# A change to a kernel

A Trainium2 kernel in Tile for eight cores. Each change is traced through the code before it is run; then its result is given, and at the end why.

## The inputs

From the reference program:

~~~python
kernel_name = 'mk_adaln_d1_jaxref_r8_f7d8bc'
~~~

The reference program's inputs, by name, type and shape, before any split over the cores:

~~~text
L0_attn_x: bfloat16 [16, 512, 128]
L0_attn_Win: bfloat16 [128, 256]
L0_attn_bin_: bfloat16 [256]
L0_attn_Bp: bfloat16 [256, 16]
L0_attn_Cp: bfloat16 [16, 256]
L0_attn_Dp: bfloat16 [256]
L0_attn_Wout: bfloat16 [256, 128]
L0_attn_bout: bfloat16 [128]
L0_ffn_Wr: bfloat16 [128, 8]
L0_ffn_br: bfloat16 [8]
L0_ffn_W1: bfloat16 [8, 128, 512]
L0_ffn_b1: bfloat16 [8, 512]
L0_ffn_g1: bfloat16 [8, 512]
L0_ffn_be1: bfloat16 [8, 512]
L0_ffn_W2: bfloat16 [8, 512, 128]
L0_ffn_b2: bfloat16 [8, 128]
L0_ffn_g2: bfloat16 [8, 128]
L0_ffn_be2: bfloat16 [8, 128]
L0_c: bfloat16 [16, 128]
L0_wmod: bfloat16 [128, 768]
~~~

## The kernel

This version passes the check below.

~~~python
from concourse import mybir
import concourse.bass as bass
from concourse.libnrt import PhysicalAddress, get_dma_mask_from_physical
ACT = mybir.ActivationFunctionType
ALU = mybir.AluOpType
AX = mybir.AxisListType
ET = mybir.EngineType
BF = mybir.dt.bfloat16
F32 = mybir.dt.float32
U32 = mybir.dt.uint32
EPS = 1e-5
def input_shard_spec():
    cores = ("core_a", "core_b", "hbm")
    return {"L0_attn_x": (cores, None, None), "L0_c": (cores, None)}
def pump(g, n=1):
    for _ in range(n):
        next(g, None)
def kernel(tc, ins, outs):
    nc = tc.nc
    out = outs[0]
    x = ins["L0_attn_x"]
    with (
        nc.allow_non_contiguous_dma(reason="small parameter vectors"),
        tc.sbuf_pool(name="const", bufs=1) as cp,
        tc.sbuf_pool(name="work", bufs=2) as wp,
        tc.sbuf_pool(name="hp", bufs=3) as hp,
        tc.psum_pool(name="psz", bufs=3) as pz,
        tc.psum_pool(name="pst", bufs=1) as pt,
        tc.psum_pool(name="psq", bufs=2) as pq,
        tc.manual_schedule(engines={ET.PE, ET.DVE, ET.Activation, ET.Pool, ET.SP}),
    ):
        def zt(name="z", dt=F32):
            return pz.tile([128, 512], dt, name=name, tag="z")
        x_sb = cp.tile([128, 2, 4, 128], BF, name="x_sb")
        xv = x.rearrange("b (p t) d -> p b t d", t=4)
        c_sb = cp.tile([2, 128], BF, name="c_sb")
        wmod = cp.tile([128, 768], BF, name="wmod")
        win = cp.tile([128, 256], BF, name="win")
        wout = cp.tile([128, 2, 128], BF, name="wout")
        pv = cp.tile([128, 2, 2], BF, name="pv")
        bp = cp.tile([128, 2, 16], BF, name="bp")
        cpt = cp.tile([16, 256], BF, name="cpt")
        bout = cp.tile([1, 128], BF, name="bout")
        wr = cp.tile([128, 8], BF, name="wr")
        br = cp.tile([1, 8], BF, name="br")
        vec = cp.tile([128, 3, 8, 4], BF, name="vec")
        w1 = cp.tile([128, 8, 512], BF, name="w1")
        w2 = cp.tile([128, 8, 4, 128], BF, name="w2")
        ebv = cp.tile([8, 3, 128], BF, name="ebv")
        ident = cp.tile([128, 128], BF, name="ident")
        ones = cp.tile([128, 512], BF, name="ones")
        dec = cp.tile([128, 512], F32, name="dec")
        iota8 = cp.tile([128, 8], F32, name="iota8")
        nhalf = cp.tile([128, 8], F32, name="nhalf")
        w2g = cp.tile([128, 8, 4, 130], BF, name="w2g")
        def ldw(e0, n):
            nc.sync.dma_start(out=w1[:, e0 : e0 + n], in_=ins["L0_ffn_W1"][e0 : e0 + n].rearrange("e d f -> d e f"))
            nc.sync.dma_start(
                out=w2[:, e0 : e0 + n], in_=ins["L0_ffn_W2"][e0 : e0 + n].rearrange("e (p c) d -> p e c d", c=4)
            )
        nc.sync.dma_start(out=x_sb[:, 0], in_=xv[:, 0])
        nc.scalar.dma_start(out=c_sb[:], in_=ins["L0_c"][:, :])
        nc.vector.memset(ident[:], 1.0)
        nc.vector.memset(ones[:], 1.0)
        nc.vector.memset(nhalf[:], -0.5)
        nc.gpsimd.affine_select(out=ident[:], in_=ident[:], pattern=[[-1, 128]], compare_op=ALU.is_equal, fill=0.0, base=0, channel_multiplier=1)
        nc.scalar.dma_start(out=wmod[:], in_=ins["L0_wmod"][:, :])
        nc.sync.dma_start(out=x_sb[:, 1], in_=xv[:, 1])
        nc.gpsimd.dma_start(out=pv[:, 0], in_=ins["L0_attn_bin_"].rearrange("(j p) -> p j", p=128))
        nc.sync.dma_start(out=win[:], in_=ins["L0_attn_Win"][:, :])
        nc.gpsimd.dma_start(out=pv[:, 1], in_=ins["L0_attn_Dp"].rearrange("(j p) -> p j", p=128))
        nc.sync.dma_start(out=bp[:], in_=ins["L0_attn_Bp"].rearrange("(j p) s -> p j s", p=128))
        nc.gpsimd.dma_start(out=cpt[:], in_=ins["L0_attn_Cp"][:, :])
        nc.sync.dma_start(out=wout[:], in_=ins["L0_attn_Wout"].rearrange("(j p) d -> p j d", p=128))
        nc.sync.dma_start(out=bout[:], in_=ins["L0_attn_bout"].rearrange("(a d) -> a d", a=1))
        nc.gpsimd.memset(dec[:], 0.9)
        nc.gpsimd.memset(w2g[:, :, :, 128:130], 1.0)
        nc.gpsimd.iota(iota8[:], pattern=[[1, 8]], base=0, channel_multiplier=0, allow_small_or_imprecise_dtypes=True)
        ldw(0, 1)
        for i, n in enumerate(("L0_ffn_b1", "L0_ffn_g1", "L0_ffn_be1")):
            nc.sync.dma_start(out=vec[:, i], in_=ins[n].rearrange("e (p c) -> p e c", c=4))
        nc.sync.dma_start(out=wr[:], in_=ins["L0_ffn_Wr"][:, :])
        nc.sync.dma_start(out=br[:], in_=ins["L0_ffn_br"].rearrange("(a d) -> a d", a=1))
        ldw(1, 1)
        ldw(2, 2)
        ldw(4, 2)
        ldw(6, 2)
        for i, n in enumerate(("L0_ffn_b2", "L0_ffn_g2", "L0_ffn_be2")):
            nc.sync.dma_start(out=ebv[:, i], in_=ins[n][:, :])
        sil = cp.tile([128, 2], F32, name="sil")
        sp = cp.tile([128, 3, 2], BF, name="sp")
        rem = cp.tile([128, 2, 2], F32, name="rem")
        mod = cp.tile([128, 4, 2], F32, name="mod")
        sgn = cp.tile([128, 2, 2, 128], F32, name="sgn")
        gab = cp.tile([128, 2, 2, 128], F32, name="gab")
        wws = cp.tile([128, 2, 2, 128], BF, name="wws")
        gat = cp.tile([128, 2, 2, 128], BF, name="gat")
        pvf = cp.tile([128, 2, 2], F32, name="pvf")
        bc = cp.tile([128, 2, 16], F32, name="bc")
        wsc = cp.tile([128, 2], F32, name="wsc")
        wsk = cp.tile([128, 2, 2, 2, 128], BF, name="wsk")
        gbo = cp.tile([1, 2, 4, 128], BF, name="gbo")
        vecf = cp.tile([128, 3, 8, 4], F32, name="vecf")
        oc = cp.tile([128, 8, 8], BF, name="oc")
        bd = cp.tile([128, 4, 8, 8], BF, name="bd")
        tab = cp.tile([8, 2, 512], BF, name="tab")
        mg = pq.tile([128, 2, 512], F32, name="mg", tag="Q")
        xpp = pq.tile([128, 2, 512], F32, name="xpp", tag="Q")
        def clampgate(i):
            g = mg[:, 1, i * 256 : i * 256 + 256]
            f = lambda a: a[:, i].rearrange("p b d -> p (b d)")
            nc.vector.tensor_scalar(f(sgn), g, 0.0, 0.5, ALU.is_ge, ALU.subtract)
            nc.vector.scalar_tensor_tensor(f(gab), f(sgn), 4.0, g, ALU.mult, ALU.mult)
            nc.vector.scalar_tensor_tensor(f(gat), f(gab), 0.5, f(sgn), ALU.max, ALU.mult)
        def mod_gen():
            ct = pt.tile([128, 512], BF, name="ct", tag="T")
            nc.tensor.transpose(ct[:, 0:2], c_sb[:], ident[0:2, 0:2])
            nc.scalar.activation(sil[:], ct[:, 0:2], ACT.Silu)
            yield
            nc.vector.tensor_copy(sp[:, 0], sil[:])
            nc.vector.tensor_tensor(rem[:, 0], sil[:], sp[:, 0], ALU.subtract)
            nc.vector.tensor_copy(sp[:, 1], rem[:, 0])
            nc.vector.tensor_tensor(rem[:, 1], rem[:, 0], sp[:, 1], ALU.subtract)
            nc.vector.tensor_copy(sp[:, 2], rem[:, 1])
            for i, j in enumerate((0, 1, 3, 4)):
                for k in range(3):
                    nc.tensor.matmul(mg[:, 0, 2 * i : 2 * i + 2], wmod[:, j * 128 : j * 128 + 128], sp[:, k], start=k == 0, stop=k == 2)
            for i, j in enumerate((2, 5)):
                for b in range(2):
                    for k in range(3):
                        nc.tensor.matmul(
                            mg[:, 1, (2 * i + b) * 128 : (2 * i + b) * 128 + 128],
                            sp[:, k, b : b + 1].to_broadcast([128, 128]),
                            wmod[:, j * 128 : j * 128 + 128],
                            start=k == 0,
                            stop=k == 2,
                        )
            yield
            m_v = mg[:, 0, 0:8].rearrange("p (i b) -> p i b", b=2)
            nc.vector.tensor_copy(mod[:, 0::2], m_v[:, 0::2])
            nc.vector.tensor_scalar(mod[:, 1::2], m_v[:, 1::2], 1.0, None, ALU.add)
            clampgate(0)
            yield
            ct2 = pt.tile([128, 512], BF, name="ct2", tag="T")
            for j in range(2):
                nc.tensor.transpose(ct2[:, j * 16 : j * 16 + 16], cpt[:, j * 128 : j * 128 + 128], ident[0:16, 0:16])
            nc.vector.tensor_copy(pvf[:], pv[:])
            nc.vector.tensor_tensor(bc[:], bp[:], ct2[:, 0:32].rearrange("p (j s) -> p j s", j=2), ALU.mult)
            nc.vector.tensor_reduce(wsc[:], bc[:], AX.X, ALU.add)
            yield
            for i in range(2):
                sc = wsc if i == 0 else pvf[:, 1]
                for j in range(2):
                    nc.gpsimd.tensor_scalar(wws[:, i, j], wout[:, j], sc[:, j : j + 1], None, ALU.mult)
            for b in range(2):
                nc.vector.tensor_tensor(wsk[:, b].rearrange("p i j d -> p (i j) d"), wws[:].rearrange("p i j d -> p (i j) d"), gat[:, 0, b].unsqueeze(1).broadcast_to([128, 4, 128]), ALU.mult)
                if b == 0:
                    yield
            for b in range(2):
                nc.vector.tensor_tensor(gbo[:, b], bout[:].unsqueeze(1).broadcast_to([1, 4, 128]), gat[0:1, 0, b].unsqueeze(1).broadcast_to([1, 4, 128]), ALU.mult)
            yield
        def prep_vec():
            nc.gpsimd.tensor_copy(vecf[:], vec[:])
        def scale_w2(e, eng):
            for c in range(4):
                if eng == "act":
                    nc.scalar.activation(w2g[:, e, c, 0:128], w2[:, e, c], ACT.Copy, scale=vecf[:, 1, e, c : c + 1])
                else:
                    eng.tensor_scalar(w2g[:, e, c, 0:128], w2[:, e, c], vecf[:, 1, e, c : c + 1], None, ALU.mult)
        def tables_gen():
            nc.gpsimd.memset(oc[:], 0.0)
            nc.gpsimd.memset(bd[:], 0.0)
            for e in range(8):
                nc.gpsimd.memset(oc[:, e, e : e + 1], 1.0)
                nc.gpsimd.tensor_copy(bd[:, :, e, e], vec[:, 2, e])
            yield
            tp = pt.tile([128, 512], F32, name="tp_tab", tag="T")
            for e in range(8):
                for c in range(4):
                    nc.tensor.matmul(tp[0:8, 128:256], bd[:, c, e], w2[:, e, c], start=e == 0 and c == 0, stop=e == 7 and c == 3)
                yield
            for e in range(8):
                for c in range(4):
                    nc.tensor.matmul(tp[0:8, 0:128], oc[:, e], w2g[:, e, c, 0:128], start=e == 0 and c == 0, stop=e == 7 and c == 3)
                yield
            for b in range(2):
                nc.vector.tensor_copy(tab[:, b, 0:128], tp[0:8, 0:128])
                nc.vector.tensor_tensor(tab[:, b, 128:256], tp[0:8, 128:256], ebv[:, 0], ALU.add)
            for b in range(2):
                nc.vector.tensor_tensor(tab[:, b, 256:384], ebv[:, 1], gat[0:8, 1, b], ALU.mult)
                nc.vector.tensor_tensor(tab[:, b, 384:512], ebv[:, 2], gat[0:8, 1, b], ALU.mult)
        mine = cp.tile([128, 2, 4, 128], BF, name="mine")
        every = cp.tile([128, 2, 8, 4, 128], BF, name="every")
        def rsqrt(out_ap, var_ap, n):
            ve = wp.tile([128, 8], F32, name="ve")
            nc.vector.tensor_scalar(ve[:, :n], var_ap, EPS, None, ALU.add)
            nc.gpsimd.tensor_tensor(out_ap, ve[:, :n], nhalf[:, :n], ALU.pow)
        def ln_gen(src, xsrc, dst, b, name, i):
            mv = wp.tile([128, 4, 2], F32, name=name + "mv")
            st = wp.tile([128, 4, 6], F32, name=name + "st")
            for t in range(4):
                nc.vector.bn_stats(st[:, t], src[:, t])
            for t in range(4):
                nc.vector.bn_aggr(mv[:, t], st[:, t])
            rs = wp.tile([128, 4], F32, name=name + "rs")
            rsqrt(rs[:], mv[:, :, 1], 4)
            yield
            xn = wp.tile([128, 4, 128], BF, name=name + "xn")
            tp = zt(name=name + "tp", dt=BF)
            for t in range(4):
                nc.vector.tensor_scalar(xn[:, t], xsrc[:, t], mv[:, t, 0:1], rs[:, t : t + 1], ALU.subtract, ALU.mult)
                nc.tensor.transpose(tp[:, t * 128 : t * 128 + 128], xn[:, t], ident[:])
            yield
            nc.vector.tensor_scalar(dst[:], tp[:], mod[:, 2 * i + 1, b : b + 1], mod[:, 2 * i, b : b + 1], ALU.mult, ALU.add)
        def phase1(b, R):
            hT = wp.tile([128, 512], BF, name="hT")
            yield from ln_gen(x_sb[:, b], x_sb[:, b], hT, b, "l1", 0)
            yield
            xi = wp.tile([128, 2, 512], BF, name="xi")
            for j in range(2):
                u = zt(name="u")
                nc.tensor.matmul(u[:], win[:, j * 128 : j * 128 + 128], hT[:], start=True, stop=True)
                nc.scalar.activation(xi[:, j], u[:], ACT.Silu, bias=pvf[:, 0, j : j + 1])
            yield
            xp = xpp[:, b]
            nc.tensor.matmul(xp, ident[:], x_sb[:, b].rearrange("p t d -> p (t d)"), start=True, stop=False)
            nc.tensor.matmul(xp, ones[0:1, 0:128], gbo[:, b].rearrange("a t d -> a (t d)"), start=False, stop=False)
            si = zt(name="si")
            siv = si[:].rearrange("d (p t) -> d p t", t=4)
            for j in range(2):
                nc.tensor.matmul(siv, wsk[:, b, 0, j], xi[:, j].rearrange("i (t p) -> i p t", t=4), start=j == 0, stop=j == 1)
            z1 = wp.tile([128, 512], BF, name="z1")
            nc.vector.tensor_tensor_scan(z1[:], dec[:], si[:], 0.0, ALU.mult, ALU.add)
            for t in range(4):
                for j in range(2):
                    nc.tensor.matmul(xp[:, t * 128 : t * 128 + 128], xi[:, j, t * 128 : t * 128 + 128], wsk[:, b, 1, j], start=False, stop=False)
            yield
            z1v = z1[:].rearrange("d (p t) -> d t p", t=4)
            for t in range(4):
                nc.tensor.matmul(xp[:, t * 128 : t * 128 + 128], z1v[:, t], ident[:], start=False, stop=t == 3)
            x1 = wp.tile([128, 4, 128], F32, name="x1")
            nc.scalar.copy(x1[:].rearrange("p t d -> p (t d)"), xp)
            x2T = wp.tile([128, 512], BF, name="x2T")
            yield from ln_gen(xp.rearrange("p (t d) -> p t d", t=4), x1, x2T, b, "l2", 1)
            R.update(x1=x1, x2T=x2T)
            yield
            lg = zt(name="lg")
            for t in range(4):
                nc.tensor.matmul(lg[:, t * 8 : t * 8 + 8], x2T[:, t * 128 : t * 128 + 128], wr[:], start=True, stop=False)
                nc.tensor.matmul(lg[:, t * 8 : t * 8 + 8], ones[0:1, 0:128], br[:], start=False, stop=True)
            R["lg"] = lg
        def routing(b, R):
            lg = R["lg"]
            ls = wp.tile([128, 4, 8], F32, name="ls")
            nc.vector.tensor_copy(ls[:].rearrange("p t e -> p (t e)"), lg[:, 0:32])
            mx = wp.tile([128, 4, 8], F32, name="mx")
            mi = wp.tile([128, 4, 8], U32, name="mi")
            for t in range(4):
                nc.vector.max(mx[:, t], ls[:, t])
            for t in range(4):
                nc.vector.max_index(mi[:, t], mx[:, t], ls[:, t])
            ix = wp.tile([128, 4, 2], F32, name="ix")
            nc.vector.tensor_copy(ix[:], mi[:, :, 0:2])
            df = wp.tile([128, 4], F32, name="df")
            nc.vector.tensor_tensor(df[:], mx[:, :, 0], mx[:, :, 1], ALU.subtract)
            ab = wp.tile([128, 2, 4], F32, name="ab")
            nc.vector.tensor_tensor(ab[:, 0], ix[:, :, 0], ix[:, :, 1], ALU.min)
            nc.vector.tensor_tensor(ab[:, 1], ix[:, :, 0], ix[:, :, 1], ALU.max)
            sw = wp.tile([128, 4], F32, name="sw")
            nc.vector.tensor_tensor(sw[:], ix[:, :, 0], ix[:, :, 1], ALU.is_lt)
            oh = wp.tile([128, 2, 4, 8], F32, name="oh")
            nc.vector.tensor_tensor(
                oh[:].rearrange("p k t e -> p (k t) e"),
                ab[:].rearrange("p k t -> p (k t)").unsqueeze(2).broadcast_to([128, 8, 8]),
                iota8[:].unsqueeze(1).broadcast_to([128, 8, 8]),
                ALU.is_equal,
            )
            nc.vector.scalar_tensor_tensor(df[:], sw[:], 0.5, df[:], ALU.subtract, ALU.mult)
            gt = wp.tile([128, 2, 4], F32, name="gt")
            nc.scalar.activation(gt[:, 0], df[:], ACT.Tanh)
            R.update(oh=oh, gt=gt)
        def gates_gen(R):
            oh, gt = R["oh"], R["gt"]
            nc.vector.tensor_scalar(gt[:, 1], gt[:, 0], -0.5, 0.5, ALU.mult, ALU.add)
            nc.vector.tensor_scalar(gt[:, 0], gt[:, 0], 0.5, 0.5, ALU.mult, ALU.add)
            ohb = wp.tile([128, 3, 4, 8], BF, name="ohb")
            nc.vector.tensor_copy(ohb[:, 0:2], oh[:])
            gm2 = wp.tile([128, 2, 4, 8], F32, name="gm2")
            nc.vector.tensor_tensor(
                gm2[:].rearrange("p k t e -> p (k t) e"),
                oh[:].rearrange("p k t e -> p (k t) e"),
                gt[:].rearrange("p k t -> p (k t)").unsqueeze(2).broadcast_to([128, 8, 8]),
                ALU.mult,
            )
            nc.vector.tensor_tensor(ohb[:, 2], gm2[:, 0], gm2[:, 1], ALU.add)
            yield
            ohT = wp.tile([8, 3, 512], BF, name="ohT")
            R["ohT"] = ohT
            for k in range(3):
                o_ps = pt.tile([128, 512], BF, name="o_ps", tag="T")
                for t in range(4):
                    nc.tensor.transpose(o_ps[0:8, t * 128 : t * 128 + 128], ohb[:, k, t], ident[:])
                nc.vector.tensor_copy(ohT[:, k], o_ps[0:8, :])
                yield
        hs_split = (3, 2)
        def mm1(b, e, R, H, c):
            if c == 0:
                H["h"] = hp.tile([128, 4, 512], BF, name="h")
                H["hs"] = hp.tile([128, 4, 512], BF, name="hs")
            h, hs = H["h"], H["hs"]
            z = zt(name="zf")
            nc.tensor.matmul(z[:], w1[:, e, c::4], R["x2T"][:], start=True, stop=True)
            nc.scalar.activation(h[:, c], z[:], ACT.Relu, bias=vecf[:, 0, e, c : c + 1])
            n = hs_split[b]
            if c == n - 1:
                nc.vector.tensor_tensor(hs[:, 0:n], h[:, 0:n], h[:, 0:n], ALU.mult)
            if c >= n:
                nc.gpsimd.tensor_tensor(hs[:, c], h[:, c], h[:, c], ALU.mult)
        def mm2(e, H, t):
            if t == 0:
                H["Q"] = pq.tile([128, 2, 512], F32, name="Q", tag="Q")
            Q = H["Q"]
            o = (t % 2) * 130
            for c in range(4):
                nc.tensor.matmul(Q[:, t // 2, o : o + 129], H["h"][:, c, t * 128 : t * 128 + 128], w2g[:, e, c, 0:129], start=c == 0, stop=c == 3)
        def mm2s(H):
            Q = H["Q"]
            for t in range(4):
                o = (t % 2) * 130
                for c in range(4):
                    nc.tensor.matmul(Q[:, t // 2, o + 129 : o + 130], H["hs"][:, c, t * 128 : t * 128 + 128], ones[:, 0:1], start=c == 0, stop=c == 3)
        def select(e, H, R, k):
            if e == 0 and k == 0:
                R["S"] = wp.tile([128, 2, 4, 130], F32, name="S")
            S = R["S"]
            Qv = H["Q"][:, :, 0:260].rearrange("p a (b f) -> p a b f", b=2)
            Sv = S[:, k].rearrange("p (a b) f -> p a b f", a=2)
            if e == k:
                nc.vector.tensor_copy(Sv, Qv)
            elif e - k in range(1, 7):
                ohu = R["oh"][:].bitcast(U32)
                mask = ohu[:, k, :, e].rearrange("p (a b) -> p a b", a=2).unsqueeze(3).broadcast_to([128, 2, 2, 130])
                nc.vector.copy_predicated(Sv, mask, Qv)
        def ln2_gen(b, R):
            S, ohT, gt = R["S"], R["ohT"], R["gt"]
            nm = wp.tile([128, 2, 4], F32, name="nm")
            m2 = wp.tile([128, 2, 4], F32, name="m2")
            va = wp.tile([128, 2, 4], F32, name="va")
            rs = wp.tile([128, 2, 4], F32, name="rs")
            r = wp.tile([128, 2, 4, 128], BF, name="r")
            st2 = wp.tile([128, 2, 2, 4], F32, name="st2")
            for k in range(2):
                nc.vector.tensor_scalar(nm[:, k], S[:, k, :, 128], -1.0 / 512, None, ALU.mult)
                nc.vector.tensor_tensor(m2[:, k], nm[:, k], nm[:, k], ALU.mult)
                nc.vector.scalar_tensor_tensor(va[:, k], S[:, k, :, 129], 1.0 / 512, m2[:, k], ALU.mult, ALU.subtract)
                rsqrt(rs[:, k], va[:, k], 4)
                yield
                for th in range(2):
                    T1 = pt.tile([128, 2, 256], F32, name="T1", tag="T")
                    for tt in range(2):
                        t = th * 2 + tt
                        nc.tensor.matmul(T1[:, tt], ohT[:, k, t * 128 : t * 128 + 128], tab[:, b, 0:256], start=True, stop=True)
                    for tt in range(2):
                        t = th * 2 + tt
                        v = wp.tile([128, 128], F32, name="v")
                        nc.vector.scalar_tensor_tensor(v[:], T1[:, tt, 0:128], nm[:, k, t : t + 1], S[:, k, t, 0:128], ALU.mult, ALU.add)
                        v2 = wp.tile([128, 128], F32, name="v2")
                        nc.vector.scalar_tensor_tensor(v2[:], v[:], rs[:, k, t : t + 1], T1[:, tt, 128:256], ALU.mult, ALU.add)
                        nc.scalar.activation(r[:, k, t], v2[:], ACT.Relu, accum_out=st2[:, 0, k, t : t + 1])
                        scr = wp.tile([128, 128], BF, name="scr")
                        nc.scalar.activation(scr[:], r[:, k, t], ACT.Square, accum_out=st2[:, 1, k, t : t + 1])
                        yield
            mm = wp.tile([128, 8], F32, name="mm")
            mq = wp.tile([128, 8], F32, name="mq")
            vb = wp.tile([128, 8], F32, name="vb")
            rs2 = wp.tile([128, 8], F32, name="rs2")
            al = wp.tile([128, 8], F32, name="al")
            nc.vector.tensor_scalar(mm[:], st2[:, 0].rearrange("p k t -> p (k t)"), 1.0 / 128, None, ALU.mult)
            nc.vector.tensor_tensor(mq[:], mm[:], mm[:], ALU.mult)
            nc.vector.scalar_tensor_tensor(vb[:], st2[:, 1].rearrange("p k t -> p (k t)"), 1.0 / 128, mq[:], ALU.mult, ALU.subtract)
            rsqrt(rs2[:], vb[:], 8)
            yield
            nc.vector.tensor_tensor(al[:], rs2[:], gt[:].rearrange("p k t -> p (k t)"), ALU.mult)
            for t in range(4):
                T2 = pt.tile([128, 512], F32, name="T2", tag="T")
                ts = slice(t * 128, t * 128 + 128)
                nc.tensor.matmul(T2[:, 0:128], ohT[:, 0, ts], tab[:, b, 256:384], start=True, stop=True)
                nc.tensor.matmul(T2[:, 128:256], ohT[:, 1, ts], tab[:, b, 256:384], start=True, stop=True)
                nc.tensor.matmul(T2[:, 256:384], ohT[:, 2, ts], tab[:, b, 384:512], start=True, stop=True)
                acc = wp.tile([128, 128], F32, name="acc")
                nc.vector.tensor_tensor(acc[:], R["x1"][:, t], T2[:, 256:384], ALU.add)
                w = wp.tile([128, 2, 128], F32, name="w")
                for k in range(2):
                    u = k * 4 + t
                    nc.vector.scalar_tensor_tensor(w[:, k], r[:, k, t], mm[:, u : u + 1], T2[:, k * 128 : k * 128 + 128], ALU.subtract, ALU.mult)
                nc.vector.scalar_tensor_tensor(acc[:], w[:, 0], al[:, t : t + 1], acc[:], ALU.mult, ALU.add)
                nc.vector.scalar_tensor_tensor(mine[:, b, t], w[:, 1], al[:, 4 + t : 5 + t], acc[:], ALU.mult, ALU.add)
                yield
        Rs = [{}, {}]
        A, B, M, T = phase1(0, Rs[0]), phase1(1, Rs[1]), mod_gen(), tables_gen()
        pump(A)
        pump(M)
        pump(M)
        pump(B)
        pump(A)
        pump(M)
        pump(A)
        pump(M)
        pump(A)
        pump(M)
        pump(B)
        pump(M)
        pump(A)
        prep_vec()
        pump(B)
        pump(B)
        pump(A)
        scale_w2(0, "act")
        pump(B)
        pump(A)
        pump(A)
        pump(A)
        steps = [(b, e) for b in range(2) for e in range(8)]
        Hs = [{} for _ in steps]
        for c in range(4):
            mm1(0, 0, Rs[0], Hs[0], c)
        pump(B)
        routing(0, Rs[0])
        scale_w2(1, nc.gpsimd)
        clampgate(1)
        def bg0():
            yield from B
            routing(1, Rs[1])
            yield
            yield from gates_gen(Rs[0])
            yield from gates_gen(Rs[1])
            yield from T
        bg = [bg0(), None]
        for s, (b, e) in enumerate(steps):
            if b == 1 and e == 0:
                pump(bg[0], 100)
            for t in range(4):
                if s + 1 < len(steps):
                    mm1(*steps[s + 1], Rs[steps[s + 1][0]], Hs[s + 1], t)
                mm2(e, Hs[s], t)
                if s > 0 and t in (0, 2):
                    select(steps[s - 1][1], Hs[s - 1], Rs[steps[s - 1][0]], t // 2)
                if b == 0:
                    pump(bg[0], 1)
                elif e >= 1:
                    if bg[1] is None:
                        bg[1] = ln2_gen(0, Rs[0])
                    pump(bg[1], 1)
            mm2s(Hs[s])
            if b == 0 and e + 2 < 8:
                scale_w2(e + 2, nc.gpsimd)
        pump(bg[1], 100)
        for k in range(2):
            select(7, Hs[15], Rs[1], k)
        pump(ln2_gen(1, Rs[1]), 100)
        ov = out.rearrange("(r b) (p t) d -> p b r t d", b=2, t=4)
        nc.vector.tensor_copy(every[:, :, 0], mine[:])
        with tc.collective(replica_groups=[list(range(8))], shared_outs=[every[:]], sems=2) as cc:
            for arm in tc.SwitchCoreId([ET.Pool, ET.SP, ET.Activation], n=128):
                pa = arm.pa
                chip0 = pa.phys - pa.phys % 8
                rank = arm.logical % 8
                peers = {PhysicalAddress.from_phys(p, node_id=arm.node_id_4).to_logical() % 8: p for p in range(chip0, chip0 + 8)}
                dst = peers[0]
                dpa = PhysicalAddress.from_phys(dst, node_id=arm.node_id_4)
                if rank == 0:
                    cc.wait_entry_barrier(synchronizes=[every[:]])
                    inc = sum(bin(get_dma_mask_from_physical(peers[r], dst)).count("1") for r in range(1, 8))
                    for b in range(2):
                        cc.wait_inc(cc.sems[b], inc, acquire=[every[:, b]])
                        (nc.sync if b == 0 else nc.scalar).dma_start(out=ov[:, b], in_=every[:, b])
                else:
                    mask = get_dma_mask_from_physical(pa.phys, dst)
                    for b in range(2):
                        cc.remote_dma(every[:, b, rank], mine[:, b], remote_sem=cc.sems[b], pid=dpa.pnc, routing_id=dpa.rid, dma_engine_mask=mask)
~~~

## The check

Each version is built for the chip and then run in the instruction-level simulator with its race detector on. The run must end, and the outputs must be finite and agree with the reference within bounds. A version can fail by a data race, a semaphore race, a deadlock, NaN or inf, wrong values, a read of memory that it has not written, or a refusal by the build. The simulator fills memory that was never written with NaN and refuses most reads of bytes that still belong to an earlier tile. Tile gives a tile its slot at its first write; tiles of one tag take their slots in the order in which the code first writes them, while other ready work may be reordered; a deadlock over slots is found when the kernel is built. The race detector takes semaphore waits and drains, with what follows from them, as order. Queue order serves between TensorE's matmuls and transposes, except in the row-tile case below; on another engine it does not order a compute instruction's write after an earlier compute instruction's read, whatever the distance. It also counts as data races, when nothing orders them, two engines on one PSUM bank and 32-partition quadrant, reads included; two matmuls from different row tiles of one tiling mode into one bank and quadrant; and two Pool instructions in which different Q7 cores both read or both write the same 16 partitions, the cores being counted from each operand's start partition. A wait on an engine's compute instruction covers its earlier compute instructions. Most reads of SBUF or PSUM bytes last written under another tensor's name are refused, padding included.

## Change 1, to the kernel above

~~~diff
--- before.py
+++ after.py
@@ -33,79 +33,83 @@
             return pz.tile([128, 512], dt, name=name, tag="z")
         x_sb = cp.tile([128, 2, 4, 128], BF, name="x_sb")
         xv = x.rearrange("b (p t) d -> p b t d", t=4)
-        c_sb = cp.tile([2, 128], BF, name="c_sb")
+        rows1 = cp.tile([6, 128], BF, name="rows1")
+        rows2 = cp.tile([96, 128], BF, name="rows2")
         wmod = cp.tile([128, 768], BF, name="wmod")
         win = cp.tile([128, 256], BF, name="win")
         wout = cp.tile([128, 2, 128], BF, name="wout")
-        pv = cp.tile([128, 2, 2], BF, name="pv")
         bp = cp.tile([128, 2, 16], BF, name="bp")
         cpt = cp.tile([16, 256], BF, name="cpt")
         bout = cp.tile([1, 128], BF, name="bout")
         wr = cp.tile([128, 8], BF, name="wr")
         br = cp.tile([1, 8], BF, name="br")
-        vec = cp.tile([128, 3, 8, 4], BF, name="vec")
         w1 = cp.tile([128, 8, 512], BF, name="w1")
         w2 = cp.tile([128, 8, 4, 128], BF, name="w2")
-        ebv = cp.tile([8, 3, 128], BF, name="ebv")
+        ebv = cp.tile([8, 2, 128], BF, name="ebv")
+        eb2 = cp.tile([16, 128], BF, name="eb2")
         ident = cp.tile([128, 128], BF, name="ident")
         ones = cp.tile([128, 512], BF, name="ones")
         dec = cp.tile([128, 512], F32, name="dec")
         iota8 = cp.tile([128, 8], F32, name="iota8")
         nhalf = cp.tile([128, 8], F32, name="nhalf")
         w2g = cp.tile([128, 8, 4, 130], BF, name="w2g")
-        def ldw(e0, n):
+        gbd = cp.tile([128, 4, 8, 16], BF, name="gbd")
+        def ldw1(e0, n):
             nc.sync.dma_start(out=w1[:, e0 : e0 + n], in_=ins["L0_ffn_W1"][e0 : e0 + n].rearrange("e d f -> d e f"))
+        def ldw2(e0, n):
             nc.sync.dma_start(
-                out=w2[:, e0 : e0 + n], in_=ins["L0_ffn_W2"][e0 : e0 + n].rearrange("e (p c) d -> p e c d", c=4)
+                out=w2[:, e0 : e0 + n], in_=ins["L0_ffn_W2"][e0 : e0 + n].rearrange("e (c p) d -> p e c d", c=4)
             )
+        nc.gpsimd.memset(ident[:], 1.0)
+        nc.gpsimd.affine_select(out=ident[:], in_=ident[:], pattern=[[-1, 128]], compare_op=ALU.is_equal, fill=0.0, base=0, channel_multiplier=1)
         nc.sync.dma_start(out=x_sb[:, 0], in_=xv[:, 0])
-        nc.scalar.dma_start(out=c_sb[:], in_=ins["L0_c"][:, :])
-        nc.vector.memset(ident[:], 1.0)
+        nc.scalar.dma_start(out=rows1[0:2], in_=ins["L0_c"][:, :])
+        nc.sync.dma_start(out=rows1[2:4], in_=ins["L0_attn_bin_"].rearrange("(j p) -> j p", p=128))
+        nc.scalar.dma_start(out=wmod[:], in_=ins["L0_wmod"][:, :])
+        nc.gpsimd.dma_start(out=rows1[4:6], in_=ins["L0_attn_Dp"].rearrange("(j p) -> j p", p=128))
+        nc.sync.dma_start(out=win[:], in_=ins["L0_attn_Win"][:, :])
+        nc.sync.dma_start(out=x_sb[:, 1], in_=xv[:, 1])
+        nc.gpsimd.dma_start(out=cpt[:], in_=ins["L0_attn_Cp"][:, :])
+        nc.gpsimd.dma_start(out=bp[:], in_=ins["L0_attn_Bp"].rearrange("(j p) s -> p j s", p=128))
+        nc.sync.dma_start(out=wout[:], in_=ins["L0_attn_Wout"].rearrange("(j p) d -> p j d", p=128))
+        nc.vector.memset(nhalf[:], -0.5)
         nc.vector.memset(ones[:], 1.0)
-        nc.vector.memset(nhalf[:], -0.5)
-        nc.gpsimd.affine_select(out=ident[:], in_=ident[:], pattern=[[-1, 128]], compare_op=ALU.is_equal, fill=0.0, base=0, channel_multiplier=1)
-        nc.scalar.dma_start(out=wmod[:], in_=ins["L0_wmod"][:, :])
-        nc.sync.dma_start(out=x_sb[:, 1], in_=xv[:, 1])
-        nc.gpsimd.dma_start(out=pv[:, 0], in_=ins["L0_attn_bin_"].rearrange("(j p) -> p j", p=128))
-        nc.sync.dma_start(out=win[:], in_=ins["L0_attn_Win"][:, :])
-        nc.gpsimd.dma_start(out=pv[:, 1], in_=ins["L0_attn_Dp"].rearrange("(j p) -> p j", p=128))
-        nc.sync.dma_start(out=bp[:], in_=ins["L0_attn_Bp"].rearrange("(j p) s -> p j s", p=128))
-        nc.gpsimd.dma_start(out=cpt[:], in_=ins["L0_attn_Cp"][:, :])
-        nc.sync.dma_start(out=wout[:], in_=ins["L0_attn_Wout"].rearrange("(j p) d -> p j d", p=128))
+        nc.vector.memset(dec[:], 0.9)
         nc.sync.dma_start(out=bout[:], in_=ins["L0_attn_bout"].rearrange("(a d) -> a d", a=1))
-        nc.gpsimd.memset(dec[:], 0.9)
-        nc.gpsimd.memset(w2g[:, :, :, 128:130], 1.0)
-        nc.gpsimd.iota(iota8[:], pattern=[[1, 8]], base=0, channel_multiplier=0, allow_small_or_imprecise_dtypes=True)
-        ldw(0, 1)
         for i, n in enumerate(("L0_ffn_b1", "L0_ffn_g1", "L0_ffn_be1")):
-            nc.sync.dma_start(out=vec[:, i], in_=ins[n].rearrange("e (p c) -> p e c", c=4))
+            nc.sync.dma_start(out=rows2[32 * i : 32 * i + 32], in_=ins[n].rearrange("e (c p) -> (e c) p", p=128))
+        ldw2(0, 1)
+        ldw1(0, 1)
         nc.sync.dma_start(out=wr[:], in_=ins["L0_ffn_Wr"][:, :])
         nc.sync.dma_start(out=br[:], in_=ins["L0_ffn_br"].rearrange("(a d) -> a d", a=1))
-        ldw(1, 1)
-        ldw(2, 2)
-        ldw(4, 2)
-        ldw(6, 2)
-        for i, n in enumerate(("L0_ffn_b2", "L0_ffn_g2", "L0_ffn_be2")):
+        ldw2(1, 1)
+        ldw1(1, 1)
+        ldw2(2, 2)
+        ldw1(2, 2)
+        ldw2(4, 2)
+        ldw2(6, 2)
+        ldw1(4, 2)
+        ldw1(6, 2)
+        for i, n in enumerate(("L0_ffn_g2", "L0_ffn_be2")):
             nc.sync.dma_start(out=ebv[:, i], in_=ins[n][:, :])
+        nc.sync.dma_start(out=eb2[8:16], in_=ins["L0_ffn_b2"][:, :])
         sil = cp.tile([128, 2], F32, name="sil")
         sp = cp.tile([128, 3, 2], BF, name="sp")
         rem = cp.tile([128, 2, 2], F32, name="rem")
         mod = cp.tile([128, 4, 2], F32, name="mod")
         sgn = cp.tile([128, 2, 2, 128], F32, name="sgn")
         gab = cp.tile([128, 2, 2, 128], F32, name="gab")
+        gat = cp.tile([128, 2, 2, 128], BF, name="gat")
         wws = cp.tile([128, 2, 2, 128], BF, name="wws")
-        gat = cp.tile([128, 2, 2, 128], BF, name="gat")
         pvf = cp.tile([128, 2, 2], F32, name="pvf")
         bc = cp.tile([128, 2, 16], F32, name="bc")
         wsc = cp.tile([128, 2], F32, name="wsc")
         wsk = cp.tile([128, 2, 2, 2, 128], BF, name="wsk")
-        gbo = cp.tile([1, 2, 4, 128], BF, name="gbo")
+        gbo = cp.tile([1, 2, 128], BF, name="gbo")
         vecf = cp.tile([128, 3, 8, 4], F32, name="vecf")
-        oc = cp.tile([128, 8, 8], BF, name="oc")
-        bd = cp.tile([128, 4, 8, 8], BF, name="bd")
+        tmp = cp.tile([16, 128], BF, name="tmp")
         tab = cp.tile([8, 2, 512], BF, name="tab")
         mg = pq.tile([128, 2, 512], F32, name="mg", tag="Q")
-        xpp = pq.tile([128, 2, 512], F32, name="xpp", tag="Q")
         def clampgate(i):
             g = mg[:, 1, i * 256 : i * 256 + 256]
             f = lambda a: a[:, i].rearrange("p b d -> p (b d)")
@@ -114,88 +118,83 @@
             nc.vector.scalar_tensor_tensor(f(gat), f(gab), 0.5, f(sgn), ALU.max, ALU.mult)
         def mod_gen():
             ct = pt.tile([128, 512], BF, name="ct", tag="T")
-            nc.tensor.transpose(ct[:, 0:2], c_sb[:], ident[0:2, 0:2])
+            nc.tensor.transpose(ct[:, 0:6], rows1[:], ident[0:6, 0:6])
             nc.scalar.activation(sil[:], ct[:, 0:2], ACT.Silu)
-            yield
-            nc.vector.tensor_copy(sp[:, 0], sil[:])
-            nc.vector.tensor_tensor(rem[:, 0], sil[:], sp[:, 0], ALU.subtract)
-            nc.vector.tensor_copy(sp[:, 1], rem[:, 0])
-            nc.vector.tensor_tensor(rem[:, 1], rem[:, 0], sp[:, 1], ALU.subtract)
-            nc.vector.tensor_copy(sp[:, 2], rem[:, 1])
+            nc.scalar.copy(pvf[:].rearrange("p a j -> p (a j)"), ct[:, 2:6])
+            yield
+            nc.gpsimd.tensor_copy(sp[:, 0], sil[:])
+            nc.gpsimd.tensor_tensor(rem[:, 0], sil[:], sp[:, 0], ALU.subtract)
+            nc.gpsimd.tensor_copy(sp[:, 1], rem[:, 0])
+            nc.gpsimd.tensor_tensor(rem[:, 1], rem[:, 0], sp[:, 1], ALU.subtract)
+            nc.gpsimd.tensor_copy(sp[:, 2], rem[:, 1])
             for i, j in enumerate((0, 1, 3, 4)):
                 for k in range(3):
                     nc.tensor.matmul(mg[:, 0, 2 * i : 2 * i + 2], wmod[:, j * 128 : j * 128 + 128], sp[:, k], start=k == 0, stop=k == 2)
-            for i, j in enumerate((2, 5)):
-                for b in range(2):
-                    for k in range(3):
-                        nc.tensor.matmul(
-                            mg[:, 1, (2 * i + b) * 128 : (2 * i + b) * 128 + 128],
-                            sp[:, k, b : b + 1].to_broadcast([128, 128]),
-                            wmod[:, j * 128 : j * 128 + 128],
-                            start=k == 0,
-                            stop=k == 2,
-                        )
+            gmm(0)
             yield
             m_v = mg[:, 0, 0:8].rearrange("p (i b) -> p i b", b=2)
             nc.vector.tensor_copy(mod[:, 0::2], m_v[:, 0::2])
             nc.vector.tensor_scalar(mod[:, 1::2], m_v[:, 1::2], 1.0, None, ALU.add)
-            clampgate(0)
-            yield
             ct2 = pt.tile([128, 512], BF, name="ct2", tag="T")
             for j in range(2):
                 nc.tensor.transpose(ct2[:, j * 16 : j * 16 + 16], cpt[:, j * 128 : j * 128 + 128], ident[0:16, 0:16])
-            nc.vector.tensor_copy(pvf[:], pv[:])
             nc.vector.tensor_tensor(bc[:], bp[:], ct2[:, 0:32].rearrange("p (j s) -> p j s", j=2), ALU.mult)
             nc.vector.tensor_reduce(wsc[:], bc[:], AX.X, ALU.add)
-            yield
             for i in range(2):
-                sc = wsc if i == 0 else pvf[:, 1]
-                for j in range(2):
-                    nc.gpsimd.tensor_scalar(wws[:, i, j], wout[:, j], sc[:, j : j + 1], None, ALU.mult)
+                sc = wsc[:] if i == 0 else pvf[:, 1]
+                nc.gpsimd.tensor_tensor(wws[:, i], wout[:], sc.unsqueeze(2).broadcast_to([128, 2, 128]), ALU.mult)
+            yield
+            clampgate(0)
+            nc.gpsimd.tensor_tensor(gbo[:], bout[:].unsqueeze(1).broadcast_to([1, 2, 128]), gat[0:1, 0], ALU.mult)
+            yield
             for b in range(2):
                 nc.vector.tensor_tensor(wsk[:, b].rearrange("p i j d -> p (i j) d"), wws[:].rearrange("p i j d -> p (i j) d"), gat[:, 0, b].unsqueeze(1).broadcast_to([128, 4, 128]), ALU.mult)
-                if b == 0:
-                    yield
+                yield
+        def gmm(i):
+            j = (2, 5)[i]
             for b in range(2):
-                nc.vector.tensor_tensor(gbo[:, b], bout[:].unsqueeze(1).broadcast_to([1, 4, 128]), gat[0:1, 0, b].unsqueeze(1).broadcast_to([1, 4, 128]), ALU.mult)
-            yield
+                for k in range(3):
+                    nc.tensor.matmul(
+                        mg[:, 1, (2 * i + b) * 128 : (2 * i + b) * 128 + 128],
+                        sp[:, k, b : b + 1].to_broadcast([128, 128]),
+                        wmod[:, j * 128 : j * 128 + 128],
+                        start=k == 0,
+                        stop=k == 2,
+                    )
         def prep_vec():
-            nc.gpsimd.tensor_copy(vecf[:], vec[:])
+            vp = pt.tile([128, 512], BF, name="vp", tag="T")
+            nc.tensor.transpose(vp[:, 0:96], rows2[:], ident[0:96, 0:96])
+            nc.scalar.copy(vecf[:].rearrange("p i e c -> p (i e c)"), vp[:, 0:96])
+            for i in range(2):
+                dg = gbd[:].rearrange("p c e m -> p c (e m)")[:, :, 8 * i : 8 * i + 120 : 17]
+                nc.gpsimd.tensor_copy(dg, vecf[:, 1 + i].rearrange("p e c -> p c e"))
         def scale_w2(e, eng):
-            for c in range(4):
-                if eng == "act":
+            if eng == "act":
+                for c in range(4):
                     nc.scalar.activation(w2g[:, e, c, 0:128], w2[:, e, c], ACT.Copy, scale=vecf[:, 1, e, c : c + 1])
-                else:
-                    eng.tensor_scalar(w2g[:, e, c, 0:128], w2[:, e, c], vecf[:, 1, e, c : c + 1], None, ALU.mult)
+            else:
+                eng.tensor_tensor(w2g[:, e, :, 0:128], w2[:, e], vecf[:, 1, e].unsqueeze(2).broadcast_to([128, 4, 128]), ALU.mult)
         def tables_gen():
-            nc.gpsimd.memset(oc[:], 0.0)
-            nc.gpsimd.memset(bd[:], 0.0)
-            for e in range(8):
-                nc.gpsimd.memset(oc[:, e, e : e + 1], 1.0)
-                nc.gpsimd.tensor_copy(bd[:, :, e, e], vec[:, 2, e])
-            yield
             tp = pt.tile([128, 512], F32, name="tp_tab", tag="T")
             for e in range(8):
                 for c in range(4):
-                    nc.tensor.matmul(tp[0:8, 128:256], bd[:, c, e], w2[:, e, c], start=e == 0 and c == 0, stop=e == 7 and c == 3)
-                yield
-            for e in range(8):
-                for c in range(4):
-                    nc.tensor.matmul(tp[0:8, 0:128], oc[:, e], w2g[:, e, c, 0:128], start=e == 0 and c == 0, stop=e == 7 and c == 3)
-                yield
+                    nc.tensor.matmul(tp[0:16, 0:128], gbd[:, c, e], w2[:, e, c], start=e == 0 and c == 0, stop=e == 7 and c == 3)
+                if e % 2:
+                    yield
             for b in range(2):
                 nc.vector.tensor_copy(tab[:, b, 0:128], tp[0:8, 0:128])
-                nc.vector.tensor_tensor(tab[:, b, 128:256], tp[0:8, 128:256], ebv[:, 0], ALU.add)
+            nc.vector.tensor_tensor(tmp[:], tp[0:16, 0:128], eb2[:], ALU.add)
             for b in range(2):
-                nc.vector.tensor_tensor(tab[:, b, 256:384], ebv[:, 1], gat[0:8, 1, b], ALU.mult)
-                nc.vector.tensor_tensor(tab[:, b, 384:512], ebv[:, 2], gat[0:8, 1, b], ALU.mult)
+                nc.sync.dma_start(out=tab[:, b, 128:256], in_=tmp[8:16])
+                nc.gpsimd.tensor_tensor(tab[:, b, 256:384], ebv[:, 0], gat[0:8, 1, b], ALU.mult)
+                nc.gpsimd.tensor_tensor(tab[:, b, 384:512], ebv[:, 1], gat[0:8, 1, b], ALU.mult)
         mine = cp.tile([128, 2, 4, 128], BF, name="mine")
         every = cp.tile([128, 2, 8, 4, 128], BF, name="every")
         def rsqrt(out_ap, var_ap, n):
             ve = wp.tile([128, 8], F32, name="ve")
             nc.vector.tensor_scalar(ve[:, :n], var_ap, EPS, None, ALU.add)
             nc.gpsimd.tensor_tensor(out_ap, ve[:, :n], nhalf[:, :n], ALU.pow)
-        def ln_gen(src, xsrc, dst, b, name, i):
+        def ln_gen(src, xsrc, dst, b, name, i, cpy=None):
             mv = wp.tile([128, 4, 2], F32, name=name + "mv")
             st = wp.tile([128, 4, 6], F32, name=name + "st")
             for t in range(4):
@@ -204,6 +203,8 @@
                 nc.vector.bn_aggr(mv[:, t], st[:, t])
             rs = wp.tile([128, 4], F32, name=name + "rs")
             rsqrt(rs[:], mv[:, :, 1], 4)
+            if cpy is not None:
+                nc.scalar.copy(cpy[:], src)
             yield
             xn = wp.tile([128, 4, 128], BF, name=name + "xn")
             tp = zt(name=name + "tp", dt=BF)
@@ -211,7 +212,7 @@
                 nc.vector.tensor_scalar(xn[:, t], xsrc[:, t], mv[:, t, 0:1], rs[:, t : t + 1], ALU.subtract, ALU.mult)
                 nc.tensor.transpose(tp[:, t * 128 : t * 128 + 128], xn[:, t], ident[:])
             yield
-            nc.vector.tensor_scalar(dst[:], tp[:], mod[:, 2 * i + 1, b : b + 1], mod[:, 2 * i, b : b + 1], ALU.mult, ALU.add)
+            nc.scalar.activation(dst[:], tp[:], ACT.Identity, bias=mod[:, 2 * i, b : b + 1], scale=mod[:, 2 * i + 1, b : b + 1])
         def phase1(b, R):
             hT = wp.tile([128, 512], BF, name="hT")
             yield from ln_gen(x_sb[:, b], x_sb[:, b], hT, b, "l1", 0)
@@ -222,9 +223,10 @@
                 nc.tensor.matmul(u[:], win[:, j * 128 : j * 128 + 128], hT[:], start=True, stop=True)
                 nc.scalar.activation(xi[:, j], u[:], ACT.Silu, bias=pvf[:, 0, j : j + 1])
             yield
-            xp = xpp[:, b]
+            xpt = pq.tile([128, 2, 512], F32, name="xp", tag="Q")
+            xp = xpt[:, 0]
             nc.tensor.matmul(xp, ident[:], x_sb[:, b].rearrange("p t d -> p (t d)"), start=True, stop=False)
-            nc.tensor.matmul(xp, ones[0:1, 0:128], gbo[:, b].rearrange("a t d -> a (t d)"), start=False, stop=False)
+            nc.tensor.matmul(xp.rearrange("p (t d) -> p t d", t=4), ones[0:1, 0:128], gbo[:, b].unsqueeze(1).broadcast_to([1, 4, 128]), start=False, stop=False)
             si = zt(name="si")
             siv = si[:].rearrange("d (p t) -> d p t", t=4)
             for j in range(2):
@@ -239,9 +241,9 @@
             for t in range(4):
                 nc.tensor.matmul(xp[:, t * 128 : t * 128 + 128], z1v[:, t], ident[:], start=False, stop=t == 3)
             x1 = wp.tile([128, 4, 128], F32, name="x1")
-            nc.scalar.copy(x1[:].rearrange("p t d -> p (t d)"), xp)
             x2T = wp.tile([128, 512], BF, name="x2T")
-            yield from ln_gen(xp.rearrange("p (t d) -> p t d", t=4), x1, x2T, b, "l2", 1)
+            xp3 = xp.rearrange("p (t d) -> p t d", t=4)
+            yield from ln_gen(xp3, x1, x2T, b, "l2", 1, x1)
             R.update(x1=x1, x2T=x2T)
             yield
             lg = zt(name="lg")
@@ -309,7 +311,7 @@
                 H["hs"] = hp.tile([128, 4, 512], BF, name="hs")
             h, hs = H["h"], H["hs"]
             z = zt(name="zf")
-            nc.tensor.matmul(z[:], w1[:, e, c::4], R["x2T"][:], start=True, stop=True)
+            nc.tensor.matmul(z[:], w1[:, e, c * 128 : c * 128 + 128], R["x2T"][:], start=True, stop=True)
             nc.scalar.activation(h[:, c], z[:], ACT.Relu, bias=vecf[:, 0, e, c : c + 1])
             n = hs_split[b]
             if c == n - 1:
@@ -400,41 +402,47 @@
         A, B, M, T = phase1(0, Rs[0]), phase1(1, Rs[1]), mod_gen(), tables_gen()
         pump(A)
         pump(M)
-        pump(M)
-        pump(B)
-        pump(A)
-        pump(M)
-        pump(A)
-        pump(M)
-        pump(A)
-        pump(M)
-        pump(B)
-        pump(M)
-        pump(A)
+        nc.gpsimd.memset(gbd[:], 0.0)
+        pump(M)
+        pump(B)
+        pump(A)
+        pump(M)
+        pump(A)
+        pump(M)
+        pump(A)
+        pump(M)
         prep_vec()
-        pump(B)
-        pump(B)
-        pump(A)
-        scale_w2(0, "act")
-        pump(B)
-        pump(A)
-        pump(A)
-        pump(A)
+        pump(A)
+        pump(B)
+        pump(B)
+        pump(M)
+        nc.gpsimd.memset(eb2[0:8], 0.0)
+        nc.gpsimd.memset(w2g[:, :, :, 128:130], 1.0)
+        nc.gpsimd.iota(iota8[:], pattern=[[1, 8]], base=0, channel_multiplier=0, allow_small_or_imprecise_dtypes=True)
+        scale_w2(0, nc.gpsimd)
+        pump(B)
+        pump(A)
+        gmm(1)
+        pump(T)
+        pump(A)
+        scale_w2(1, nc.gpsimd)
+        pump(A)
+        pump(B)
         steps = [(b, e) for b in range(2) for e in range(8)]
         Hs = [{} for _ in steps]
         for c in range(4):
             mm1(0, 0, Rs[0], Hs[0], c)
-        pump(B)
+        pump(A)
         routing(0, Rs[0])
-        scale_w2(1, nc.gpsimd)
+        pump(B)
         clampgate(1)
         def bg0():
             yield from B
             routing(1, Rs[1])
             yield
+            yield from T
             yield from gates_gen(Rs[0])
             yield from gates_gen(Rs[1])
-            yield from T
         bg = [bg0(), None]
         for s, (b, e) in enumerate(steps):
             if b == 1 and e == 0:
~~~

### Trace

1. The hunks in order.
 - Tiles: `c_sb`, `pv` and `vec` give way to `rows1` [6,128] and `rows2` [96,128]. `ebv` shrinks; `eb2` [16,128], `gbd` [128,4,8,16] and `tmp` are new; `oc` and `bd` go.
 - Loads: `ldw` splits in two, W2 is read as `(c p)`, vector rows load contiguously, queues change, and the `ident` and `dec` memsets swap engines.
 - `xpp` (tag Q) is removed; `gbo` becomes [1,2,128].
 - `mod_gen`: a 6-row transpose, the split on Pool, `gmm` split out, `wws` and `gbo` on Pool.
 - `prep_vec`, `scale_w2` and `tables_gen` are rewritten (tag T).
 - `ln_gen`: copy moved in, final affine on ScalarE. `phase1`: own `xpt` (tag Q).
 - `mm1`: contiguous W1 columns. The pump order and `bg0` order change.

2. Rows into `pvf`. `rows1[0:2]`, `[2:4]` and `[4:6]` are written by three DMAs, covering all six partitions before `nc.tensor.transpose(ct[:, 0:6], rows1[:], ident[0:6, 0:6])`. The output is bf16 like the input, 6 columns, an even unit-step run as the Trainium skill's PSUM page requires for 2-byte transposes. `ct[:, 2:6]` holds bin j=0,1 then Dp j=0,1, which is `(a j)` of `pvf`. `pvf[:, 0, j]` is still the bias and `pvf[:, 1]` still Dp.

3. The hidden index. Row `32*i + 4*e + c` of `rows2` holds element `c*128+p`. After the transpose, `vecf[p,i,e,c]` is the value at f = c*128+p. `mm1` takes `w1[:, e, c * 128 : c * 128 + 128]`, so output partition p is f = c*128+p; `w2` is read `"e (c p) d -> p e c d"`, the same f. Bias, gain and both weights agree.

4. The diagonal in `gbd`. For i=0 the slice `0:120:17` gives 0,17,...,119, eight elements; index 17e = 16e+e, so m=e. For i=1, `8:128:17` gives 8,25,...,127, again eight, m=8+e. Destination [128,4,8] matches `vecf[:, 1 + i]` as `p c e`. The memset of `gbd` is issued after the first `pump(M)`, and `prep_vec` follows five `pump(M)`, so every zero precedes the diagonal. Both are Pool instructions from partition 0, so each Q7 core stays on its own partitions.

5. `tables_gen`. 32 matmuls with K=128, M=16 accumulate into `tp[0:16, 0:128]`, start at e=c=0, stop at e=7,c=3. Rows 0-7 hold the sums of g1*w2, rows 8-15 the sums of be1*w2. `tmp` adds `eb2`: rows 0-7 come from the Pool memset, 8-15 from the b2 DMA. All 16 rows are written before the read. The shift from partitions 8-15 to 0-7 is done by `nc.sync.dma_start(out=tab[:, b, 128:256], in_=tmp[8:16])`, shape [8,128] on both sides, which a DMA may do. Could row 0-7 be numerically off? The old table summed the rounded `w2g`; the new one sums the unrounded product. The mismatch is the mean of h times summed bf16 rounding errors, the size of rounding already in `w2g`. It stays small.

6. Tag T has one slot. First writes run ct (M1), ct2 (M3), vp (`prep_vec`, after M5), tp_tab (`pump(T)`), then o_ps, T1, T2. tp_tab stays live until the DVE reads of `tp`. Does an o_ps come between? `bg0` now places `yield from T` before both `gates_gen`, so the reads of tp_tab are issued before the first o_ps transpose. With 32 pumps in b=0, B takes 3, T about 4, gates 8; `pump(bg[0], 100)` covers any rest. No slot cycle.

7. Tag Q has two slots of two banks: Q 4 + z 3 + T 1 = 8 banks. Live tiles: mg from M2 to `clampgate(1)`, xp of batch 0 from A5. xp of batch 1 is first written at B5. Counting yields of `phase1`: A5 writes xp, A6 finishes it and issues `bn_stats` plus the copy, then A7, A8, B5. So the last readers of batch 0's xp are issued before B5 and wait for nothing later. Q of step 0 needs mg or batch 1's xp gone: B6 and `clampgate(1)` both precede the loop. This closes with no deadlock.

8. Late `gmm(1)`. It writes `mg[:, 1, 256:512]` after `clampgate(0)` at M4 read columns 0:256 of that bank. Its `start` clears bits of the bank, not data, and every earlier group there is complete. TensorE against DVE on that bank is within one tile, so the framework orders it. `clampgate(1)` follows B6, later than `gmm(1)`. `gat[:, 1]` is then ready for the Pool products in T.

9. Tag z, three slots. First writes: tp of A (A2), u, u (A4), si (A5), tp of B (B2), u, u (B4), tp (A7), si (B5), four zf, lg, and in the loop tp of B at s=0,t=0. A tile held over pumps is a tp, read at the next pump by ScalarE; between B7 and B8 only one zf is first written, and its reader is issued at once. lg of A is read by `routing(0)` directly after A9. No more than two are held.

10. Counts of `pump`. `mod_gen` has six yields and receives six pumps: `mod` (M3) precedes hT of A (A3), gbo (M4) and `wsk[:, 0]` (M5) precede A5, `wsk[:, 1]` (M6) precedes B5. `x2T` enters R at A8, before `mm1(0, 0, ...)`; lg exists at A9, before `routing(0)`.

11. `ln_gen` with `cpy`. `nc.scalar.copy(cpy[:], src)` writes x1 before the yield; `xsrc` reads come after it. ScalarE and DVE both read xp in one bank, and a read pair on one bank counts as a race. Both accesses are on the one tile, and same-bank pairs of two engines are serialized there, reads included. The affine is `ACT.Identity`, with [128,1] scale and bias; func(scale*in+bias) gives mod[2i+1]*tp + mod[2i], the removed formula. The ScalarE page lists identity among the functions.

12. New Pool operands: `sp`, `rem`, `wws`, `gbo`, `w2g`, `tab` are all SBUF, none in PSUM. All start at partition 0, so no Q7 cores cross. Broadcasts [128,2,1]→128 and [128,4,1]→128 have matching shapes.

13. The gate-bias matmul. Its rhs is `gbo[:, b].unsqueeze(1).broadcast_to([1, 4, 128])`, 512 columns, into xp as (t d); the result equals the old four copies. The w2g columns 128:130 are set on Pool before `scale_w2(0, ...)` and the first `mm2`; iota8 and nhalf precede their readers.

14. Weighing. No certain fault was found. The riskiest new access is batch 1's xp taking a Q slot while mg is still live, closed by A6 being issued before B5. Residual risk lies in the read pair on xp and in builder checks on the stepped `gbd` slice. The forecast is a pass.

Verdict before the run: it passes the check (chance of passing: 83 in 100).

### Result

The version passed the check.

## Why change 1 passed

A near version deadlocked:

~~~text
concourse.bass_interp.DeadlockException: Deadlock detected!
Tile o_ps_578 (needed by I-579, InstMatmult from kernel.py::304) is waiting for a slot of tag 'T' of pool 'pst' (bufs=1); all of that tag's slots are held by tp_tab_350.
If the tiles on a line above must be live at the same time, raise bufs= for their tag or give some of them another tag.
Core 0, ins I-580, InstMatmult from kernel.py::304 deadlocked waiting for instruction I-579, InstMatmult from kernel.py::304 to start in instruction I-580
Core 0, ins I-581, InstMatmult from kernel.py::304 deadlocked waiting for instruction I-579, InstMatmult from kernel.py::304 to start in instruction I-581
[cut]
~~~

From that version to this one:

~~~diff
--- before.py
+++ after.py
@@ -441,7 +441,7 @@
             routing(1, Rs[1])
             yield
+            yield from T
             yield from gates_gen(Rs[0])
             yield from gates_gen(Rs[1])
-            yield from T
         bg = [bg0(), None]
         for s, (b, e) in enumerate(steps):
~~~

The place that could most easily have broken is tag T of pool `pst`, declared with `bufs=1`. Change 1 advances `tables_gen` early: the added `pump(T)` stands before the step loop and writes `tp_tab` with the matmuls of e=0 and e=1, up to the first `if e % 2: yield`. From then on `tp_tab` holds the only slot until the last reads of `tp`, the `tab` copies and the add into `tmp`, which are traced only when T is driven to its end.

The line that keeps this right is `yield from T` standing before `yield from gates_gen(Rs[0])` in `bg0`. The remaining matmuls and the reads of `tp` are then issued before the first `o_ps` transpose asks for the slot.

The near version had T last. Its message says `o_ps_578` waits for tag 'T' while "all of that tag's slots are held by tp_tab_350". `gates_gen` asked for the slot before T had been driven to its end, and the matmuls that would finish `tp_tab` stood behind the blocked transposes in the scheduled PE order. In the kernel before the change T also stood last, but no `pump(T)` preceded the gates, so `tp_tab` was first written after every `o_ps`. The rule, tiles of one tag taking slots in first-write order, is the check's.

On a chip. No chip run of this version is shown, and a pass in the simulator leaves that open.

The trace in hindsight. The forecast was right. Step 6 decided it: it named the single T slot, the early `pump(T)` and the new order in `bg0`. Step 9 holds. Counting pumps, B receives six before the loop and A nine; B7 falls at s=0,t=0 and B8 at t=1, and between them only one `zf` of tag z is first written. Each `u`, `si`, `zf` and `lg` has its readers issued before the next tile of the tag is first written, so at most a `tp` and one `zf` are held. Step 10's counts stand: six yields, six pumps. The pass settles the doubts of step 14 on the xp read pair and the stepped `gbd` slice for the checker.

To carry over. When a generator that first writes a tile of a one-slot tag is advanced earlier, check that its last reads are issued before any other tile of that tag is first written.
